# A change to a kernel

A Trainium2 kernel in raw Bass. Each change is traced through the code before it is run; then its result is given, and at the end why.

## The reference

~~~python
import numpy as np
import jax
import jax.numpy as jnp
def _softmax(x, axis=-1):
    return jax.nn.softmax(x, axis=axis)
def _gelu(x):
    return jax.nn.gelu(x, approximate=True)
def _silu(x):
    return jax.nn.silu(x)
def _sigmoid(x):
    return jax.nn.sigmoid(x)
def _layernorm(x, axis=-1, eps=1e-05):
    m = jnp.mean(x, axis=axis, keepdims=True)
    v = jnp.var(x, axis=axis, keepdims=True)
    return (x - m) / jnp.sqrt(v + eps)
def _scatter_add(tgt, idx, src, axis=0):
    return tgt.at[idx].add(src)
def _segment_sum(src, seg, n):
    return jax.ops.segment_sum(src, seg, n)
kernel_name = 'mk_adj_resnorm_d1_adj_r2_f619af'
def setup_inputs(seed: int=0):
    np.random.seed(seed)
    _w = jnp.asarray
    def _rec_inputs():
        import jax
        import jax.numpy as jnp
        _gk = jax.random.key(seed)
        x = -0.0002928 + 1 * jax.random.normal(jax.random.fold_in(_gk, 1), (8, 1024, 128), jnp.float32)
        _w = (1.0 + jnp.arange(1024, dtype=jnp.float32)) ** (-0.5)
        _w = _w / _w.mean()
        _pij = jnp.clip(0.015625 * _w[:, None] * _w[None, :], 0.0, 1.0)
        _a = jax.random.uniform(jax.random.fold_in(_gk, 2), (8, 1024, 1024)) < _pij
        adj = _a.astype(jnp.int32)
        return (x, adj)
    x, adj = _rec_inputs()
    def _L0_gnn_setup():
        import jax, jax.numpy as jnp
        import numpy as np
        B, N, D_IN, D_OUT, R = (8, 1024, 128, 128, 4)
        key = jax.random.key(seed)
        k1, k2, k3, k4 = jax.random.split(key, 4)
        x = jax.random.normal(k1, (B, N, D_IN), dtype=jnp.float32)
        adj = jnp.zeros((1,), dtype=jnp.float32)
        relation = jax.random.randint(k2, (B, N, N), 0, R + 1, dtype=jnp.int32)
        weight = jax.random.normal(k3, (R, D_IN, D_OUT), dtype=jnp.float32) * 0.05
        bias = jax.random.normal(k4, (D_OUT,), dtype=jnp.float32) * 0.05
        return {'x': x, 'adj': adj, 'relation': relation, 'weight': weight, 'bias': bias}
    _L0_gnn_all = _L0_gnn_setup()
    _L0_gnn_in = {k: v for k, v in _L0_gnn_all.items() if k in ('adj', 'weight', 'bias')}
    del _L0_gnn_all
    return {'x': x, 'adj': adj, 'L0_gnn_adj': _L0_gnn_in['adj'], 'L0_gnn_weight': _L0_gnn_in['weight'], 'L0_gnn_bias': _L0_gnn_in['bias']}
def reference(x, adj, L0_gnn_adj, L0_gnn_weight, L0_gnn_bias):
    import jax
    import jax.numpy as jnp
    def _L0_gnn_ref(x, adj, relation, weight, bias):
        import jax, jax.numpy as jnp
        import numpy as np
        B, N, D_IN, D_OUT, R = (8, 1024, 128, 128, 4)
        rel_ids = jnp.arange(1, weight.shape[0] + 1, dtype=relation.dtype)
        masks = (relation[None] == rel_ids[:, None, None, None]).astype(x.dtype)
        h = jnp.einsum('rbnm,bmd->rbnd', masks, x)
        y = jnp.einsum('rbnd,rdo->bno', h, weight)
        return y + bias
    x = _layernorm(x + _L0_gnn_ref(x, L0_gnn_adj, adj, L0_gnn_weight, L0_gnn_bias), axis=-1)
    return x
_drawn_inputs = setup_inputs
def setup_inputs(seed=0):
    import zlib
    import numpy as np
    out = dict(_drawn_inputs(seed))
    spreads = {}
    factors = {}
    for name, (base, spread) in spreads.items():
        noise = np.random.default_rng([zlib.crc32(name.encode()), seed]).standard_normal(out[name].shape)
        drawn = base * np.exp(spread * noise) if base else spread * noise
        out[name] = jnp.asarray(drawn.astype(out[name].dtype))
    for name, factor in factors.items():
        out[name] = (out[name] * factor).astype(out[name].dtype)
    return out
~~~

## The kernel

This version passes the check below.

~~~python
import concourse.bass as bass
from concourse import mybir
from contextlib import ExitStack
WORD = 4
CH = 4
SET = 60.0
CAP = 2.0
FULL = 2048.5
TOP_BITS = 0xFFFFF000
def relational_layer(nc, x, adj, weight, bias, out):
    fp32, fp32r, bf16 = mybir.dt.float32, mybir.dt.float32r, mybir.dt.bfloat16
    code = mybir.dt.float8e5
    i32, u32, u8 = mybir.dt.int32, mybir.dt.uint32, mybir.dt.uint8
    ALU, ACT, AX = mybir.AluOpType, mybir.ActivationFunctionType, mybir.AxisListType
    B, N, D = x.shape
    R = weight.shape[0]
    P = 128
    TILES = N // P
    J = N // (WORD * P)
    O = TILES // CH
    OP = O * P
    HT = 2 * O
    UNITS = CH * B
    HALVES = 2 * B
    NADJ = 8
    NX = 4
    NMASK = 4
    NMT = 4
    NTOTAL = 3
    NBANK = 3
    NTP = 3
    NY = 2
    BANK = 512
    EPS = 1e-5
    LAST = B - 1
    PARTS = (0, 32, 64)
    x_p = x.rearrange("b (p t) d -> b p (t d)", p=P)
    out_p = out.rearrange("b (p t) d -> b p (t d)", p=P)
    adj_p = adj.rearrange("b (p c o) m -> b c p (o m)", p=P, c=CH)
    ctx = ExitStack()
    with ctx:
        def sb(name, shape, dt):
            return ctx.enter_context(nc.sbuf_tensor(name, shape, dt))
        def pb(name, shape, dt):
            return ctx.enter_context(nc.psum_tensor(name, shape, dt))
        def sem(name):
            return ctx.enter_context(nc.semaphore(name))
        adj_sb = sb("adj_sb", [P, NADJ, O * N], i32)
        mask = sb("mask", [P, NMASK, O * N], u8)
        maskT = sb("maskT", [P, NMT, J, WORD, OP], fp32r)
        counts = sb("counts", [P, UNITS], fp32)
        x_sb = sb("x_sb", [P, NX, TILES, D], fp32)
        x_top = sb("x_top", [P, TILES, D], u32)
        x_hi = sb("x_hi", [P, 2, TILES, D], fp32r)
        x_lo = sb("x_lo", [P, 2, TILES, D], fp32r)
        h_sb = sb("h_sb", [P, 2, HT, P], fp32)
        w_sb = sb("w_sb", [P, R, D], fp32)
        bias_rows = sb("bias_rows", [P, D], fp32)
        bias_rest = sb("bias_rest", [P, D], fp32)
        bias_fine = sb("bias_fine", [P, D], fp32)
        bias_parts = sb("bias_parts", [P, D], bf16)
        spread = sb("spread", [P, P], bf16)
        identity = sb("identity", [P, P], fp32)
        ones = sb("ones", [P, P], fp32)
        power = sb("power", [P, TILES], fp32)
        eps = sb("eps", [P, TILES], fp32)
        total = sb("total", [P, NTOTAL, TILES, D], fp32)
        stats = sb("stats", [P, 2, TILES, 6], fp32)
        mean_var = sb("mean_var", [P, 2, TILES, 2], fp32)
        var_eps = sb("var_eps", [P, 2, TILES], fp32)
        minus_mean = sb("minus_mean", [P, 2, TILES], fp32)
        scale = sb("scale", [P, 2, TILES], fp32)
        shift = sb("shift", [P, 2, TILES], fp32)
        out_sb = sb("out_sb", [P, B, TILES, D], fp32)
        above = sb("above", [P, 2], fp32)
        warm = sb("warm", [P, BANK], bf16)
        scratch = sb("scratch", [P, R * CH + 2], fp32)
        act_scratch = sb("act_scratch", [P, R * CH + 1], fp32)
        flag = sb("flag", [1, 1], i32)
        h_all = adj_sb[:, CH:CH + 2].rearrange("d n w -> d (n w)").bitcast(fp32).rearrange(
            "d (r t p) -> d r t p", r=R, t=TILES)
        h_ps = pb("h_ps", [P, NBANK, BANK], fp32)
        y_ps = pb("y_ps", [P, NY, HT, D], fp32)
        tp_ps = pb("tp_ps", [P, NTP, BANK], fp32)
        weights_loaded = sem("weights_loaded")
        bias_cleared = sem("bias_cleared")
        bias_loaded = sem("bias_loaded")
        bias_split = sem("bias_split")
        const_set = sem("const_set")
        warm_set = sem("warm_set")
        scratch_set = sem("scratch_set")
        x_loaded = [sem(f"x_loaded{s}") for s in range(NX)]
        adj_loaded = [sem(f"adj_loaded{s}") for s in range(NADJ)]
        masked = sem("masked")
        turned = sem("turned")
        expanded = sem("expanded")
        topped = sem("topped")
        hi_made = sem("hi_made")
        lo_made = sem("lo_made")
        multiplied = sem("multiplied")
        h_copied = sem("h_copied")
        projected = sem("projected")
        added = sem("added")
        measured = sem("measured")
        aggregated = sem("aggregated")
        var_ready = sem("var_ready")
        negated = sem("negated")
        scaled = sem("scaled")
        shifted = sem("shifted")
        normed = sem("normed")
        act_normed = sem("act_normed")
        stored = sem("stored")
        flag_step = sem("flag_step")
        flag_counted = sem("flag_counted")
        flag_ready = sem("flag_ready")
        g_loaded = sem("g_loaded")
        g_topped = sem("g_topped")
        g_split = sem("g_split")
        g_masked = sem("g_masked")
        g_turned = sem("g_turned")
        g_expanded = sem("g_expanded")
        g_multiplied = sem("g_multiplied")
        g_h_copied = sem("g_h_copied")
        g_projected = sem("g_projected")
        g_added = sem("g_added")
        g_measured = sem("g_measured")
        g_aggregated = sem("g_aggregated")
        g_var_ready = sem("g_var_ready")
        g_scaled = sem("g_scaled")
        g_normed = sem("g_normed")
        g_stored = sem("g_stored")
        ALL = slice(0, TILES)
        HALF = [slice(0, HT), slice(HT, TILES)]
        QUARTER = [slice(c * O, (c + 1) * O) for c in range(CH)]
        def flat(tiles):
            return tiles.rearrange("p t d -> p (t d)")
        def upper(values):
            return values.bitcast(bf16).rearrange("p (d two) -> p two d", two=2)[:, 1, :]
        def load_adj(eng, b, ch, slot, done):
            eng.dma_start(adj_sb[:, slot], adj_p[b, ch]).then_inc(done, 16)
        def load_x(eng, b, slot, done):
            eng.dma_start(flat(x_sb[:, slot]), x_p[b]).then_inc(done, 16)
        def store(eng, b, place, tiles, done):
            eng.dma_start(out_p[b][:, tiles.start * D:tiles.stop * D], flat(out_sb[:, place, tiles])).then_inc(done, 16)
        def take_top(x_slot, done):
            nc.vector.tensor_scalar(flat(x_top[:, :]), flat(x_sb[:, x_slot]).bitcast(u32), TOP_BITS, None,
                                    ALU.bitwise_and).then_inc(done, 1)
        def take_lo(eng, x_slot, slot, done):
            eng.tensor_tensor(flat(x_lo[:, slot]), flat(x_sb[:, x_slot]), flat(x_top[:, :]).bitcast(fp32),
                              ALU.subtract).then_inc(done, 1)
        def turn_words(of, bank, done):
            words = of.bitcast(fp32).rearrange("p (o k j) -> p o j k", o=O, j=J)
            for j in range(J):
                for o in range(O):
                    place = (j * O + o) * P
                    last = nc.tensor.transpose(tp_ps[:, bank, place:place + P], words[:, o, j], identity[:, :])
            last.then_inc(done, 1)
        def turned_codes(bank):
            return tp_ps[:, bank].bitcast(code).rearrange("k (j q e) -> k j e q", j=J, e=WORD)
        def part_products(part, slot, places, bank, first, last_part):
            n = (places.stop - places.start) * OP
            for t in range(TILES):
                last = nc.tensor.matmul(h_ps[:, bank, 0:n], (x_hi, x_lo)[part][:, slot, t, :],
                                        maskT[:, places, t // WORD, t % WORD, :],
                                        start=(first and t == 0), stop=(last_part and t == TILES - 1))
            return last
        def spread_bias(y, tiles):
            n = tiles.stop - tiles.start
            nc.tensor.matmul(y[:, 0:n, :], spread[:, :], bias_parts[:, :].unsqueeze(1).to_broadcast([P, n, D]),
                             start=True, stop=False)
        def project(h_of, y, relations, tiles, done, by):
            for n, s in enumerate(range(tiles.start, tiles.stop)):
                for r in range(relations):
                    last = nc.tensor.matmul(y[:, n, :], h_of(r)[:, s], w_sb[:, r, :], start=False,
                                            stop=(r == relations - 1 and s == tiles.stop - 1))
            last.then_inc(done, by)
        def measure_rows(slot, place, tiles, done, by):
            for s in range(tiles.start, tiles.stop):
                last = nc.vector.bn_stats(stats[:, slot, s, :], total[:, place, s, :])
            last.then_inc(done, by)
        def aggregate_rows(slot, tiles, done, by):
            for s in range(tiles.start, tiles.stop):
                last = nc.vector.bn_aggr(mean_var[:, slot, s, :], stats[:, slot, s, :])
            last.then_inc(done, by)
        def lift_variance(slot, tiles, done, by):
            n = tiles.stop - tiles.start
            nc.vector.tensor_tensor(var_eps[:, slot, tiles], mean_var[:, slot, tiles, 1], eps[:, 0:n], ALU.add).then_inc(done, by)
        def row_scales(slot, tiles, done, by):
            nc.gpsimd.tensor_tensor(scale[:, slot, tiles], var_eps[:, slot, tiles], power[:, tiles], ALU.pow).then_inc(done, by)
        def normalize(b, slot, place, tiles, done, by):
            for s in tiles:
                last = nc.vector.scalar_tensor_tensor(out_sb[:, b, s, :], total[:, place, s, :], mean_var[:, slot, s, 0:1],
                                                      scale[:, slot, s:s + 1].to_broadcast([P, D]), ALU.subtract, ALU.mult)
            last.then_inc(done, by)
        block = ctx.enter_context(nc.Block())
        @block.sync
        def _(sp):
            def load_unit(u):
                if u >= NADJ:
                    sp.wait_ge(masked, u - NADJ + 1)
                load_adj(sp, u // CH, u % CH, u % NADJ, adj_loaded[u % NADJ])
            def load_batch(b):
                if b >= NX:
                    sp.wait_ge(added, CH * (b - NX + 1))
                load_x(sp, b, b % NX, x_loaded[b % NX])
            load_unit(0)
            load_batch(0)
            for u in range(1, UNITS):
                load_unit(u)
                if u % CH == (2 if u >= CH else 3) and u // CH + 1 < B:
                    load_batch(u // CH + 1)
            for b in range(LAST):
                sp.wait_ge(normed, CH * (b + 1))
                sp.wait_ge(act_normed, CH * (b + 1))
                store(sp, b, b, ALL, stored)
            sp.wait_ge(normed, CH * LAST + 2)
            sp.wait_ge(act_normed, CH * LAST + 2)
            store(sp, LAST, LAST, HALF[0], stored)
            for c in range(2):
                sp.wait_ge(normed, CH * LAST + 3 + c)
                sp.wait_ge(act_normed, CH * LAST + 3)
                store(sp, LAST, LAST, QUARTER[2 + c], stored)
            sp.wait_ge(flag_ready, 1)
            again = sp.value_load(flag[0:1, 0:1], min_val=0, max_val=P)
            sp.wait_ge(stored, 16 * (LAST + 3))
            with sp.If(again > 0):
                sp.dma_start(w_sb[:, 1:R, :], weight[1:R].rearrange("r d o -> d r o")).then_inc(weights_loaded, 16)
                sp.sem_inc(g_stored, 16)
                with sp.Fori(0, B) as b:
                    sp.wait_ge(g_stored, 16 * (b + 1))
                    load_x(sp, b, 0, g_loaded)
                    for ch in range(CH):
                        load_adj(sp, b, ch, ch, g_loaded)
                    sp.wait_ge(g_normed, b + 1)
                    store(sp, b, 0, ALL, g_stored)
                sp.wait_ge(g_stored, 16 * (B + 1))
            sp.end_ifs()
        @block.gpsimd
        def _(pool):
            nc.gpsimd.memset(warm[:, :], 0.0).then_inc(warm_set, 1)
            nc.gpsimd.memset(bias_rows[:, :], 0.0).then_inc(bias_cleared, 1)
            nc.gpsimd.memset(ones[:, :], 1.0).then_inc(const_set, 1)
            pool.wait_ge(const_set, 1)
            nc.gpsimd.affine_select(identity[:, :], ones[:, :], [[-1, P]], ALU.is_equal, 0.0, base=0,
                                    channel_multiplier=1).then_inc(const_set, 1)
            nc.gpsimd.memset(power[:, :], -0.5).then_inc(const_set, 1)
            nc.gpsimd.memset(eps[:, :], EPS).then_inc(const_set, 1)
            nc.gpsimd.memset(spread[:, :], 1.0).then_inc(const_set, 1)
            nc.gpsimd.memset(bias_parts[:, :], 0.0).then_inc(bias_split, 1)
            def split_bias():
                pool.wait_ge(bias_loaded, 16 * len(PARTS))
                nc.gpsimd.tensor_tensor(bias_rest[:, :], bias_rows[:, :], upper(bias_rows[:, :]),
                                        ALU.subtract).then_inc(bias_split, 1)
                pool.wait_ge(bias_split, 2)
                nc.gpsimd.tensor_tensor(bias_fine[:, :], bias_rest[:, :], upper(bias_rest[:, :]),
                                        ALU.subtract).then_inc(bias_split, 1)
            def hi(b):
                pool.wait_ge(topped, b + 1)
                if b >= 2:
                    pool.wait_ge(multiplied, CH * (b - 1))
                nc.gpsimd.tensor_copy(flat(x_hi[:, b % 2]), flat(x_top[:, :]).bitcast(fp32)).then_inc(hi_made, 1)
            def lo(b):
                take_lo(nc.gpsimd, b % NX, b % 2, lo_made)
            def scales(b, tiles, count, by):
                pool.wait_ge(var_ready, count)
                if b >= 2:
                    pool.wait_ge(normed, CH * (b - 1))
                    pool.wait_ge(act_normed, CH * (b - 1))
                nc.gpsimd.tensor_scalar(minus_mean[:, b % 2, tiles], mean_var[:, b % 2, tiles, 0], -1.0, 0.0,
                                        ALU.mult, ALU.add).then_inc(negated, by)
                row_scales(b % 2, tiles, scaled, by)
                pool.wait_ge(scaled, count)
                pool.wait_ge(negated, count)
                nc.gpsimd.tensor_tensor(shift[:, b % 2, tiles], minus_mean[:, b % 2, tiles], scale[:, b % 2, tiles],
                                        ALU.mult).then_inc(shifted, by)
            def scales_half(hf):
                scales(hf // 2, HALF[hf % 2], 2 * (hf + 1), 2)
            hi(0)
            split_bias()
            for b in range(B):
                if b + 1 < B:
                    hi(b + 1)
                if b >= 1:
                    scales_half(2 * b - 1)
                if b + 1 < B:
                    lo(b + 1)
                scales_half(2 * b)
            scales(LAST, QUARTER[2], 2 * (HALVES - 1) + 1, 1)
            pool.wait_ge(var_ready, 2 * HALVES)
            row_scales(LAST % 2, QUARTER[3], scaled, 1)
            pool.wait_ge(flag_ready, 1)
            again = pool.value_load(flag[0:1, 0:1], min_val=0, max_val=P)
            with pool.If(again > 0):
                with pool.Fori(0, B) as b:
                    pool.wait_ge(g_topped, b + 1)
                    take_lo(nc.gpsimd, 0, 0, g_split)
                    nc.gpsimd.tensor_copy(flat(x_hi[:, 0]), flat(x_top[:, :]).bitcast(fp32)).then_inc(g_split, 1)
                    pool.wait_ge(g_var_ready, b + 1)
                    row_scales(0, ALL, g_scaled, 1)
            pool.end_ifs()
        @block.scalar
        def _(act):
            def expand(u):
                act.wait_ge(turned, u + 1)
                if u >= NMT:
                    act.wait_ge(multiplied, u - NMT + 1)
                nc.scalar.activation(maskT[:, u % NMT], turned_codes(u % NTP), ACT.Copy,
                                     accum_out=counts[:, u:u + 1]).then_inc(expanded, 1)
            def copy_half(hf):
                act.wait_ge(multiplied, 2 * (hf + 1))
                if hf >= 2:
                    act.wait_ge(projected, 2 * (hf - 1))
                nc.scalar.activation(h_sb[:, hf % 2].rearrange("d t p -> d (t p)"), h_ps[:, hf % NBANK],
                                     ACT.Copy).then_inc(h_copied, 2)
            def copy_quarter(hf, c):
                act.wait_ge(multiplied, 2 * hf + c + 1)
                if hf >= 2:
                    act.wait_ge(projected, 2 * (hf - 1))
                nc.scalar.activation(h_sb[:, hf % 2, QUARTER[c]].rearrange("d t p -> d (t p)"),
                                     h_ps[:, (hf + c) % NBANK, 0:OP], ACT.Copy).then_inc(h_copied, 1)
            def finish(b, tiles, count, by):
                act.wait_ge(shifted, count)
                for s in tiles:
                    last = nc.scalar.activation(out_sb[:, b, s, :], total[:, b % NTOTAL, s, :], ACT.Identity,
                                                bias=shift[:, b % 2, s:s + 1], scale=scale[:, b % 2, s:s + 1])
                last.then_inc(act_normed, by)
            def finish_half(hf):
                finish(hf // 2, range(HT * (hf % 2) + 1, HT * (hf % 2) + HT, O), 2 * (hf + 1), 2)
            act.wait_ge(bias_cleared, 1)
            for q in PARTS:
                act.dma_start(bias_rows[q:q + 1, :], bias.unsqueeze(0)).then_inc(bias_loaded, 16)
            act.dma_start(w_sb[:, 0, :], weight[0]).then_inc(weights_loaded, 16)
            expand(0)
            expand(1)
            copy_quarter(0, 0)
            expand(2)
            copy_quarter(0, 1)
            expand(3)
            expand(4)
            copy_half(1)
            expand(5)
            for hf in range(2, HALVES - 1):
                if hf > 2:
                    copy_half(hf - 1)
                expand(2 * hf + 2)
                expand(2 * hf + 3)
                if hf >= 3:
                    finish_half(hf - 3)
            copy_half(HALVES - 2)
            finish_half(HALVES - 4)
            copy_quarter(HALVES - 1, 0)
            finish_half(HALVES - 3)
            copy_quarter(HALVES - 1, 1)
            finish_half(HALVES - 2)
            finish(LAST, (HT + 1,), 2 * (HALVES - 1) + 1, 1)
            act.wait_ge(scratch_set, 1)
            act.wait_ge(flag_ready, 1)
            again = act.value_load(flag[0:1, 0:1], min_val=0, max_val=P)
            with act.If(again > 0):
                with act.Fori(0, B) as b:
                    for r in range(R):
                        for half in range(2):
                            for ch in (2 * half, 2 * half + 1):
                                k = CH * R * b + CH * r + ch
                                act.wait_ge(g_turned, k + 1)
                                if r > 0:
                                    act.wait_ge(g_multiplied, 2 * R * b + 2 * r + half - 1)
                                nc.scalar.copy(act_scratch[:, CH * r + ch + 1:CH * r + ch + 2], act_scratch[:, 0:1])
                                nc.scalar.activation(maskT[:, ch], turned_codes(ch % NTP), ACT.Copy).then_inc(g_expanded, 1)
                            act.wait_ge(g_multiplied, 2 * R * b + 2 * r + half + 1)
                            nc.scalar.copy(h_all[:, r, HALF[half]].rearrange("d t p -> d (t p)"),
                                           h_ps[:, half]).then_inc(g_h_copied, 1)
            act.end_ifs()
        @block.vector
        def _(dve):
            nc.vector.memset(act_scratch[:, :], 0.0).then_inc(scratch_set, 1)
            def convert(u):
                dve.wait_ge(adj_loaded[u % NADJ], 16 * (u // NADJ + 1))
                if u >= NMASK:
                    dve.wait_ge(turned, u - NMASK + 1)
                nc.vector.tensor_scalar(mask[:, u % NMASK], adj_sb[:, u % NADJ].bitcast(u32), CAP, SET,
                                        ALU.min, ALU.mult).then_inc(masked, 1)
            def top(b):
                dve.wait_ge(x_loaded[b % NX], 16 * (b // NX + 1))
                if b >= 1:
                    dve.wait_ge(hi_made, b)
                    dve.wait_ge(lo_made, b)
                take_top(b % NX, topped)
            def add(b, y, tiles, count, by):
                dve.wait_ge(projected, count)
                if b >= NTOTAL:
                    dve.wait_ge(act_normed, CH * (b - NTOTAL + 1))
                nc.vector.tensor_tensor(total[:, b % NTOTAL, tiles], y, x_sb[:, b % NX, tiles], ALU.add).then_inc(added, by)
            def measure(b, tiles, count, by):
                dve.wait_ge(added, count)
                measure_rows(b % 2, b % NTOTAL, tiles, measured, by)
            def variances(b, tiles, count, by):
                if count == 2:
                    dve.wait_ge(const_set, 5)
                dve.wait_ge(measured, count)
                aggregate_rows(b % 2, tiles, aggregated, by)
                dve.wait_ge(aggregated, count)
                lift_variance(b % 2, tiles, var_ready, by)
            def finish(b, tiles, count, by):
                dve.wait_ge(scaled, count)
                normalize(b, b % 2, b % NTOTAL, tiles, normed, by)
            def add_half(hf):
                add(hf // 2, y_ps[:, hf % NY], HALF[hf % 2], 2 * (hf + 1), 2)
            def measure_half(hf):
                if hf >= 4:
                    dve.wait_ge(shifted, 2 * (hf - 3))
                measure(hf // 2, HALF[hf % 2], 2 * (hf + 1), 2)
                variances(hf // 2, HALF[hf % 2], 2 * (hf + 1), 2)
            def finish_half(hf):
                finish(hf // 2, range(HT * (hf % 2), HT * (hf % 2) + HT, O), 2 * (hf + 1), 2)
            def add_quarter(c):
                add(LAST, y_ps[:, (1 + c) % NY, 0:O], QUARTER[2 + c], 2 * (HALVES - 1) + c + 1, 1)
            def measure_quarter(c):
                count = 2 * (HALVES - 1) + c + 1
                measure(LAST, QUARTER[2 + c], count, 1)
                variances(LAST, QUARTER[2 + c], count, 1)
            def finish_quarter(c, tiles):
                finish(LAST, tiles, 2 * (HALVES - 1) + c + 1, 1)
            def find_others():
                dve.wait_ge(expanded, UNITS)
                nc.vector.reduce_max(above[:, 0:1], counts[:, :], AX.X).then_inc(flag_step, 1)
                dve.wait_ge(flag_step, 1)
                nc.vector.tensor_scalar(above[:, 1:2], above[:, 0:1], FULL, None, ALU.is_gt).then_inc(flag_step, 1)
            def place_bias():
                dve.wait_ge(bias_split, 3)
                for q, part in zip(PARTS, (bias_rows, bias_rest, bias_fine)):
                    last = nc.vector.tensor_copy(bias_parts[q:q + 1, :], upper(part[q:q + 1, :]))
                last.then_inc(bias_split, 1)
            convert(0)
            top(0)
            dve.wait_ge(topped, 1)
            take_lo(nc.vector, 0, 0, lo_made)
            convert(1)
            convert(2)
            place_bias()
            convert(3)
            top(1)
            convert(4)
            convert(5)
            for hf in range(1, HALVES - 1):
                for u in (2 * hf + 4, 2 * hf + 5):
                    if u < UNITS:
                        convert(u)
                if hf % 2 == 0 and hf // 2 + 1 < B:
                    top(hf // 2 + 1)
                add_half(hf - 1)
                measure_half(hf - 1)
                if hf >= 2:
                    finish_half(hf - 2)
            find_others()
            add_half(HALVES - 2)
            measure_half(HALVES - 2)
            finish_half(HALVES - 3)
            dve.wait_ge(flag_counted, 1)
            nc.vector.tensor_copy(flag[:, :], tp_ps[0:1, 0, 0:1]).then_inc(flag_ready, 1)
            add_quarter(0)
            measure_quarter(0)
            finish_half(HALVES - 2)
            add_quarter(1)
            measure_quarter(1)
            finish_quarter(0, (HT,))
            finish_quarter(1, (HT + O, HT + O + 1))
            dve.wait_ge(flag_ready, 1)
            again = dve.value_load(flag[0:1, 0:1], min_val=0, max_val=P)
            with dve.If(again > 0):
                with dve.Fori(0, B) as b:
                    dve.wait_ge(g_loaded, 16 * (1 + CH) * (b + 1))
                    nc.vector.memset(scratch[:, 0:1], 0.0)
                    take_top(0, g_topped)
                    for r in range(R):
                        for ch in range(CH):
                            if r > 0:
                                dve.wait_ge(g_turned, CH * R * b + CH * r + ch - CH + 1)
                                nc.vector.memset(scratch[:, CH * r + ch:CH * r + ch + 1], 0.0)
                            nc.vector.tensor_scalar(mask[:, ch], adj_sb[:, ch], float(r + 1), SET, ALU.is_equal,
                                                    ALU.mult).then_inc(g_masked, 1)
                    dve.wait_ge(g_projected, 2 * (b + 1))
                    for half in range(2):
                        last = nc.vector.tensor_tensor(total[:, 0, HALF[half]], y_ps[:, half], x_sb[:, 0, HALF[half]], ALU.add)
                    last.then_inc(g_added, 1)
                    dve.wait_ge(g_added, b + 1)
                    measure_rows(0, 0, ALL, g_measured, 1)
                    dve.wait_ge(g_measured, b + 1)
                    nc.vector.memset(scratch[:, R * CH:R * CH + 1], 0.0)
                    aggregate_rows(0, ALL, g_aggregated, 1)
                    dve.wait_ge(g_aggregated, b + 1)
                    lift_variance(0, ALL, g_var_ready, 1)
                    dve.wait_ge(g_scaled, b + 1)
                    normalize(0, 0, 0, range(TILES), g_normed, 1)
            dve.end_ifs()
        @block.tensor
        def _(pe):
            def turn(u):
                pe.wait_ge(masked, u + 1)
                if u >= NTP:
                    pe.wait_ge(expanded, u - NTP + 1)
                turn_words(mask[:, u % NMASK], u % NTP, turned)
            def project_half(hf):
                if hf >= NY:
                    pe.wait_ge(added, 2 * (hf - NY + 1))
                spread_bias(y_ps[:, hf % NY], HALF[0])
                pe.wait_ge(h_copied, 2 * (hf + 1))
                project(lambda r: h_sb[:, hf % 2], y_ps[:, hf % NY], 1, HALF[0], projected, 2)
            def project_quarter(hf, c):
                pe.wait_ge(added, 2 * (hf - 1 + c))
                spread_bias(y_ps[:, (1 + c) % NY], QUARTER[0])
                pe.wait_ge(h_copied, 2 * hf + c + 1)
                project(lambda r: h_sb[:, hf % 2], y_ps[:, (1 + c) % NY], 1, QUARTER[c], projected, 1)
            def hi_products(hf):
                b = hf // 2
                place = 2 * hf % NMT
                pe.wait_ge(expanded, 2 * hf + 2)
                pe.wait_ge(hi_made, b + 1)
                if hf >= NBANK:
                    pe.wait_ge(h_copied, 2 * (hf - NBANK + 1))
                part_products(0, b % 2, slice(place, place + 2), hf % NBANK, True, False)
            def lo_products(hf):
                b = hf // 2
                place = 2 * hf % NMT
                pe.wait_ge(lo_made, b + 1)
                part_products(1, b % 2, slice(place, place + 2), hf % NBANK, False, True).then_inc(multiplied, 2)
            def hi_quarter(hf, c):
                place = (2 * hf + c) % NMT
                pe.wait_ge(expanded, 2 * hf + c + 1)
                pe.wait_ge(hi_made, hf // 2 + 1)
                part_products(0, hf // 2 % 2, slice(place, place + 1), (hf + c) % NBANK, True, False)
            def lo_quarter(hf, c):
                place = (2 * hf + c) % NMT
                pe.wait_ge(lo_made, hf // 2 + 1)
                part_products(1, hf // 2 % 2, slice(place, place + 1), (hf + c) % NBANK, False, True).then_inc(multiplied, 1)
            def keep_warm(times):
                for _ in range(times):
                    nc.tensor.matmul(h_ps[:, NBANK - 1, :], warm[:, 0:P], warm[:, :], start=True, stop=True)
            pe.wait_ge(warm_set, 1)
            keep_warm(12)
            pe.wait_ge(const_set, 5)
            turn(0)
            keep_warm(8)
            hi_quarter(0, 0)
            turn(1)
            lo_quarter(0, 0)
            turn(2)
            hi_quarter(0, 1)
            lo_quarter(0, 1)
            turn(3)
            pe.wait_ge(weights_loaded, 16)
            pe.wait_ge(bias_split, 4)
            project_half(0)
            keep_warm(4)
            hi_products(1)
            turn(4)
            lo_products(1)
            turn(5)
            project_half(1)
            turn(6)
            for hf in range(2, HALVES - 1):
                hi_products(hf)
                if 2 * hf + 3 < UNITS:
                    turn(2 * hf + 3)
                if hf > 2:
                    project_half(hf - 1)
                lo_products(hf)
                if 2 * hf + 4 < UNITS:
                    turn(2 * hf + 4)
            hi_quarter(HALVES - 1, 0)
            project_half(HALVES - 2)
            lo_quarter(HALVES - 1, 0)
            hi_quarter(HALVES - 1, 1)
            pe.wait_ge(flag_step, 2)
            nc.tensor.matmul(tp_ps[0:1, 0, 0:1], above[:, 1:2], ones[:, 0:1], start=True, stop=True).then_inc(flag_counted, 1)
            project_quarter(HALVES - 1, 0)
            lo_quarter(HALVES - 1, 1)
            project_quarter(HALVES - 1, 1)
            pe.wait_ge(flag_ready, 1)
            again = pe.value_load(flag[0:1, 0:1], min_val=0, max_val=P)
            with pe.If(again > 0):
                pe.wait_ge(weights_loaded, 32)
                with pe.Fori(0, B) as b:
                    for r in range(R):
                        for half in range(2):
                            for ch in (2 * half, 2 * half + 1):
                                k = CH * R * b + CH * r + ch
                                pe.wait_ge(g_masked, k + 1)
                                if ch >= NTP:
                                    pe.wait_ge(g_expanded, k - NTP + 1)
                                elif r > 0:
                                    pe.wait_ge(g_expanded, k - ch)
                                turn_words(mask[:, ch], ch % NTP, g_turned)
                            pe.wait_ge(g_split, 2 * (b + 1))
                            pe.wait_ge(g_expanded, CH * R * b + CH * r + 2 * half + 2)
                            if r > 0:
                                pe.wait_ge(g_h_copied, 2 * R * b + 2 * r + half - 1)
                            part_products(0, 0, slice(2 * half, 2 * half + 2), half, True, False)
                            part_products(1, 0, slice(2 * half, 2 * half + 2), half, False, True).then_inc(g_multiplied, 1)
                    pe.wait_ge(g_h_copied, 2 * R * (b + 1))
                    for half in range(2):
                        spread_bias(y_ps[:, half], HALF[0])
                        project(lambda r: h_all[:, r], y_ps[:, half], R, HALF[half], g_projected, 1)
            pe.end_ifs()
_INS = ['x', 'adj', 'L0_gnn_weight', 'L0_gnn_bias']
def kernel(**inputs):
    import numpy as _np
    import concourse.bacc as _bacc
    from concourse import mybir as _mybir
    from concourse.bass_utils import run_bass_kernel_spmd as _run
    nc = _bacc.Bacc("TRN2", target_bir_lowering=False, num_devices=1)
    arrays, args = {}, []
    for name in _INS:
        a = _np.ascontiguousarray(inputs[name])
        arrays[f"in_{name}_dram"] = a
        args.append(nc.dram_tensor(f"in_{name}_dram", a.shape, _mybir.dt.from_np(a.dtype), kind="ExternalInput").ap())
    x = inputs['x']
    out = nc.dram_tensor("out_0_dram", x.shape, _mybir.dt.from_np(_np.dtype(x.dtype)), kind="ExternalOutput").ap()
    relational_layer(nc, *args, out)
    r = _run(nc, [arrays], core_ids=[0])
    return r.results[0]["out_0_dram"]
~~~

## The check

Each version is built for the chip and then run in the instruction-level simulator with its race detector on. The run must end, and the outputs must be finite and agree with the reference within bounds. A version can fail by a data race, a semaphore race, a deadlock, NaN or inf, wrong values, a read of memory that it has not written, or a refusal by the build. The simulator fills memory that was never written with NaN and refuses most reads of bytes that still belong to an earlier tile.

## Change 1, to the kernel above

~~~diff
--- before.py
+++ after.py
@@ -50,7 +50,8 @@
         maskT = sb("maskT", [P, NMT, J, WORD, OP], fp32r)
         counts = sb("counts", [P, UNITS], fp32)
         x_sb = sb("x_sb", [P, NX, TILES, D], fp32)
-        x_top = sb("x_top", [P, TILES, D], u32)
+        low_bits = sb("low_bits", [P, 2 * TILES * D], u32)
+        low_most = sb("low_most", [P, 1], fp32)
         x_hi = sb("x_hi", [P, 2, TILES, D], fp32r)
         x_lo = sb("x_lo", [P, 2, TILES, D], fp32r)
         h_sb = sb("h_sb", [P, 2, HT, P], fp32)
@@ -94,7 +95,7 @@
         masked = sem("masked")
         turned = sem("turned")
         expanded = sem("expanded")
-        topped = sem("topped")
+        low_found = sem("low_found")
         hi_made = sem("hi_made")
         lo_made = sem("lo_made")
         multiplied = sem("multiplied")
@@ -114,7 +115,7 @@
         flag_counted = sem("flag_counted")
         flag_ready = sem("flag_ready")
         g_loaded = sem("g_loaded")
-        g_topped = sem("g_topped")
+        g_hi_made = sem("g_hi_made")
         g_split = sem("g_split")
         g_masked = sem("g_masked")
         g_turned = sem("g_turned")
@@ -142,11 +143,8 @@
             eng.dma_start(flat(x_sb[:, slot]), x_p[b]).then_inc(done, 16)
         def store(eng, b, place, tiles, done):
             eng.dma_start(out_p[b][:, tiles.start * D:tiles.stop * D], flat(out_sb[:, place, tiles])).then_inc(done, 16)
-        def take_top(x_slot, done):
-            nc.vector.tensor_scalar(flat(x_top[:, :]), flat(x_sb[:, x_slot]).bitcast(u32), TOP_BITS, None,
-                                    ALU.bitwise_and).then_inc(done, 1)
         def take_lo(eng, x_slot, slot, done):
-            eng.tensor_tensor(flat(x_lo[:, slot]), flat(x_sb[:, x_slot]), flat(x_top[:, :]).bitcast(fp32),
+            eng.tensor_tensor(flat(x_lo[:, slot]), flat(x_sb[:, x_slot]), flat(x_hi[:, slot]).bitcast(fp32),
                               ALU.subtract).then_inc(done, 1)
         def turn_words(of, bank, done):
             words = of.bitcast(fp32).rearrange("p (o k j) -> p o j k", o=O, j=J)
@@ -255,11 +253,15 @@
                 nc.gpsimd.tensor_tensor(bias_fine[:, :], bias_rest[:, :], upper(bias_rest[:, :]),
                                         ALU.subtract).then_inc(bias_split, 1)
             def hi(b):
-                pool.wait_ge(topped, b + 1)
-                if b >= 2:
+                pool.wait_ge(x_loaded[b % NX], 16 * (b // NX + 1))
+                if b == 1:
+                    pool.wait_ge(lo_made, 1)
+                else:
                     pool.wait_ge(multiplied, CH * (b - 1))
-                nc.gpsimd.tensor_copy(flat(x_hi[:, b % 2]), flat(x_top[:, :]).bitcast(fp32)).then_inc(hi_made, 1)
+                nc.gpsimd.tensor_copy(flat(x_hi[:, b % 2]), flat(x_sb[:, b % NX])).then_inc(hi_made, 1)
             def lo(b):
+                pool.wait_ge(hi_made, b + 1)
+                pool.wait_ge(masked, 2 * CH * b - 2)
                 take_lo(nc.gpsimd, b % NX, b % 2, lo_made)
             def scales(b, tiles, count, by):
                 pool.wait_ge(var_ready, count)
@@ -275,15 +277,13 @@
                                         ALU.mult).then_inc(shifted, by)
             def scales_half(hf):
                 scales(hf // 2, HALF[hf % 2], 2 * (hf + 1), 2)
-            hi(0)
             split_bias()
             for b in range(B):
                 if b + 1 < B:
                     hi(b + 1)
+                    lo(b + 1)
                 if b >= 1:
                     scales_half(2 * b - 1)
-                if b + 1 < B:
-                    lo(b + 1)
                 scales_half(2 * b)
             scales(LAST, QUARTER[2], 2 * (HALVES - 1) + 1, 1)
             pool.wait_ge(var_ready, 2 * HALVES)
@@ -292,9 +292,8 @@
             again = pool.value_load(flag[0:1, 0:1], min_val=0, max_val=P)
             with pool.If(again > 0):
                 with pool.Fori(0, B) as b:
-                    pool.wait_ge(g_topped, b + 1)
+                    pool.wait_ge(g_hi_made, b + 1)
                     take_lo(nc.gpsimd, 0, 0, g_split)
-                    nc.gpsimd.tensor_copy(flat(x_hi[:, 0]), flat(x_top[:, :]).bitcast(fp32)).then_inc(g_split, 1)
                     pool.wait_ge(g_var_ready, b + 1)
                     row_scales(0, ALL, g_scaled, 1)
             pool.end_ifs()
@@ -380,12 +379,15 @@
                     dve.wait_ge(turned, u - NMASK + 1)
                 nc.vector.tensor_scalar(mask[:, u % NMASK], adj_sb[:, u % NADJ].bitcast(u32), CAP, SET,
                                         ALU.min, ALU.mult).then_inc(masked, 1)
-            def top(b):
-                dve.wait_ge(x_loaded[b % NX], 16 * (b // NX + 1))
-                if b >= 1:
-                    dve.wait_ge(hi_made, b)
-                    dve.wait_ge(lo_made, b)
-                take_top(b % NX, topped)
+            def find_low_bits():
+                dve.wait_ge(hi_made, 2)
+                nc.vector.tensor_scalar(low_bits[:, :], x_hi[:, :].rearrange("p s t d -> p (s t d)").bitcast(u32), ~TOP_BITS & 0xFFFFFFFF, None,
+                                        ALU.bitwise_and).then_inc(low_found, 1)
+                dve.wait_ge(low_found, 1)
+                nc.vector.reduce_max(low_most[:, :], low_bits[:, :], AX.X).then_inc(low_found, 1)
+                dve.wait_ge(low_found, 2)
+                nc.vector.tensor_tensor(eps[:, :], eps[:, :], low_most[:, :].to_broadcast([P, TILES]), ALU.add).then_inc(low_found, 1)
+                dve.wait_ge(low_found, 3)
             def add(b, y, tiles, count, by):
                 dve.wait_ge(projected, count)
                 if b >= NTOTAL:
@@ -397,6 +399,8 @@
             def variances(b, tiles, count, by):
                 if count == 2:
                     dve.wait_ge(const_set, 5)
+                if count == 2:
+                    find_low_bits()
                 dve.wait_ge(measured, count)
                 aggregate_rows(b % 2, tiles, aggregated, by)
                 dve.wait_ge(aggregated, count)
@@ -432,22 +436,20 @@
                     last = nc.vector.tensor_copy(bias_parts[q:q + 1, :], upper(part[q:q + 1, :]))
                 last.then_inc(bias_split, 1)
             convert(0)
-            top(0)
-            dve.wait_ge(topped, 1)
+            dve.wait_ge(x_loaded[0], 16)
+            nc.vector.tensor_copy(flat(x_hi[:, 0]), flat(x_sb[:, 0])).then_inc(hi_made, 1)
+            dve.wait_ge(hi_made, 1)
             take_lo(nc.vector, 0, 0, lo_made)
             convert(1)
             convert(2)
             place_bias()
             convert(3)
-            top(1)
             convert(4)
             convert(5)
             for hf in range(1, HALVES - 1):
                 for u in (2 * hf + 4, 2 * hf + 5):
                     if u < UNITS:
                         convert(u)
-                if hf % 2 == 0 and hf // 2 + 1 < B:
-                    top(hf // 2 + 1)
                 add_half(hf - 1)
                 measure_half(hf - 1)
                 if hf >= 2:
@@ -471,7 +473,7 @@
                 with dve.Fori(0, B) as b:
                     dve.wait_ge(g_loaded, 16 * (1 + CH) * (b + 1))
                     nc.vector.memset(scratch[:, 0:1], 0.0)
-                    take_top(0, g_topped)
+                    nc.vector.tensor_copy(flat(x_hi[:, 0]), flat(x_sb[:, 0])).then_inc(g_hi_made, 1)
                     for r in range(R):
                         for ch in range(CH):
                             if r > 0:
@@ -591,7 +593,7 @@
                                 elif r > 0:
                                     pe.wait_ge(g_expanded, k - ch)
                                 turn_words(mask[:, ch], ch % NTP, g_turned)
-                            pe.wait_ge(g_split, 2 * (b + 1))
+                            pe.wait_ge(g_split, b + 1)
                             pe.wait_ge(g_expanded, CH * R * b + CH * r + 2 * half + 2)
                             if r > 0:
                                 pe.wait_ge(g_h_copied, 2 * R * b + 2 * r + half - 1)
~~~

### Trace

1. The hunks in order.
- `x_top` is replaced by `low_bits` [P, 2048] u32 and `low_most` [P, 1] fp32.
- `topped` becomes `low_found`; `g_topped` becomes `g_hi_made`.
- `take_top` is removed; `take_lo` subtracts `x_hi[:, slot]` viewed as fp32.
- Pool `hi(b)` copies `x_sb` into `x_hi` (fp32r), waiting on `x_loaded` and on `lo_made` or `multiplied`; `lo(b)` gains waits on `hi_made` and `masked >= 2*CH*b - 2`.
- Pool order: `hi(0)` is gone; `lo(b+1)` moves directly after `hi(b+1)`.
- Pool fallback: waits on `g_hi_made`; one `g_split` increment per trip.
- DVE `top` is replaced by `find_low_bits`: reads both `x_hi` slots, writes `low_bits`, `low_most`, `eps`.
- `variances` calls it at `count == 2`.
- DVE makes `x_hi[:, 0]` and `x_lo[:, 0]`; the `top` calls are gone.
- DVE fallback copies into `x_hi[:, 0]`; PE waits `g_split >= b + 1`.

2. The new wait in `lo(b)`: `pool.wait_ge(masked, 2 * CH * b - 2)`. With CH = 4 the target is 8b - 2. `masked` is raised only by `convert(u)`, by 1, for u < UNITS = CH * B = 32, so it ends at 32 at most. The fallback raises `g_masked`, a different semaphore. Targets: lo(1) 6, lo(2) 14, lo(3) 22, lo(4) 30, lo(5) 38, lo(6) 46, lo(7) 54. The targets of lo(5) to lo(7) exceed anything the kernel can count to. The run cannot end; the remaining question is where it first stops.

3. The DVE stream, with HALVES = 16 and hf from 1 to 14. Before the loop: convert 0 to 5, `masked` = 6. Trip hf issues convert(2hf+4), convert(2hf+5), `add_half(hf-1)`, `measure_half(hf-1)`, and for hf >= 2 `finish_half(hf-2)`. `masked` is 8 after the converts of hf = 1, 10 after hf = 2, 12 after hf = 3, 14 after hf = 4 (u = 12, 13).

4. The Pool stream: `split_bias`, hi(1), lo(1), `scales_half(0)`, hi(2), lo(2), `scales_half(1)`, `scales_half(2)`, hi(3), and so on. Can lo(1) pass? It needs `masked >= 6`. convert(4) waits `turned >= 1`, convert(5) waits `turned >= 2`; `turn(0)` and `turn(1)` on PE need `masked` 1 and 2, and `hi_quarter(0, 0)` between them needs `expanded >= 1` and `hi_made >= 1`, which DVE gives before convert(1). `place_bias` waits `bias_split >= 3`, which `split_bias` gives as Pool's first step after the constants. So `masked` reaches 6 and lo(1) runs: `hi_made` = 2, `lo_made` = 2.

5. `scales_half(0)` waits `var_ready >= 2`, from `measure_half(0)` in DVE trip hf = 1. That needs `projected >= 2` (`project_half(0)`, reachable) and, in `find_low_bits`, `hi_made >= 2`, met in step 4. It runs and `scaled` = 2. hi(2) waits `x_loaded[2] >= 16` and `multiplied >= 4`. `load_batch(2)` follows `load_unit(6)` on SP with no wait; `multiplied` reaches 4 at `lo_products(1)`, which needs `lo_made >= 1`. hi(2) runs and `hi_made` = 3.

6. Can lo(2) pass? It waits `masked >= 14`, that is convert(13) in DVE trip hf = 4. To get there DVE must pass trip hf = 3, which ends in `finish_half(1)` with `dve.wait_ge(scaled, count)`, count = 2 * (1 + 1) = 4. `scaled` goes from 2 to 4 only in `scales_half(1)`, which the new order places after lo(2) on Pool. Pool waits for `masked` = 14, DVE stops at `masked` = 12 at most, and it needs `scaled` = 4 from Pool. That is a cycle.

7. DVE in fact stops earlier in trip hf = 3. `add_half(2)` waits `projected >= 6`, from `project_half(2)` in PE trip hf = 3, after `lo_products(2)` in PE trip hf = 2, which has `pe.wait_ge(lo_made, b + 1)` with b = 1, target 2. That is met by lo(1), so `project_half(2)` is reachable: `hi_products(3)` needs `expanded >= 8`, `turn(9)` needs `masked >= 10`. The opening sentence of this step is therefore wrong: DVE does pass `add_half(2)` and `measure_half(2)` and stops at `finish_half(1)`, `masked` = 12. PE then stops in trip hf = 4, where `lo_products(4)` needs `lo_made >= 3`. The cycle of step 6 holds on every schedule.

8. Is a race met before the stop? `find_low_bits` reads `x_hi[:, 0]` and `x_hi[:, 1]`. Slot 0 was written by DVE and waited on by `dve.wait_ge(hi_made, 1)`; slot 1 is covered by `hi_made >= 2`. The next write of slot 0 is hi(2) on Pool, which follows `scales_half(0)` and its wait `var_ready >= 2`; that increment comes from `lift_variance`, issued after `dve.wait_ge(low_found, 3)`, so the read has completed. The `eps` update follows `const_set >= 5` and precedes `lift_variance` by the same `low_found` wait. `low_bits` and `low_most` are each written before their first read, with waits 1 and 2.

9. Two engines now raise `hi_made` and `lo_made`. Can a wait be met by the wrong increment? hi(1) waits `lo_made >= 1`, raised by DVE's `take_lo`, which sits after `dve.wait_ge(hi_made, 1)`. Pool's first `hi_made` increment therefore follows DVE's. Pool's first `lo_made` increment in lo(1) follows the same wait on `lo_made >= 1`. The counts are unambiguous.

10. Writes of `x_lo` and `x_hi` against PE reads. hi(2) waits `multiplied >= 4`, the completion of both halves of batch 0; the Trainium skill's page on TensorE states that matmuls complete in program order, so the earlier hi products are done as well. DVE's read of `x_hi[:, 0]` in `take_lo` is covered by `lo_made >= 1`. lo(b) reads what hi(b) wrote on the same partitions after `pool.wait_ge(hi_made, b + 1)`. The slot `x_sb[:, 0]` is not reloaded before `added >= 4`, after Pool's position at the stop matters no more.

11. Operands and space. SBUF grows by 8 KiB minus 4 KiB, plus 4 bytes. Per partition: `adj_sb` 64 KiB, `mask` 8, `maskT` 32, `x_sb` 16, `low_bits` 8, `x_hi` 8, `x_lo` 8, `h_sb` 4, `w_sb` 2, `total` 12, `out_sb` 32, together 194 KiB, plus about 5 KiB of small tensors: about 199 KiB against about 208 KiB usable. It fits. The `bitwise_and` runs u32 to u32 in SBUF on VectorE. `reduce_max` converts u32 input to fp32, exact for 12-bit values. How a copy into fp32r rounds, and whether the builder objects to viewing an fp32r tensor as u32 or fp32, the Trainium skill does not say. If the copy kept the low bits, `eps` would gain up to 4095 and the values would be wrong, but outputs are compared only after a finished run.

12. The fallback is not reached. Its counts agree: one `g_split` increment per trip against `b + 1`.

13. Ranking. The cycle between lo(2) on Pool (`masked >= 14`) and `finish_half(1)` on DVE (`scaled >= 4`) is certain on every schedule, and lo(5) could never be met in any case. No race or unwritten read was found ahead of it. A refusal over the fp32r views is possible but not shown by the printed lines. The forecast is a deadlock.

Verdict before the run: it deadlocks (chance of passing: 1 in 100).

### Result

The version deadlocked.

~~~text
DeadlockException: Deadlock detected!
simulate(): machine quiescent with 26 timeline(s) still parked — deadlock:
  core 0 I-1541: parked on SemWait { wait: SyncWait { sync_type: semaphore, id: 124, ant_name: Some("lo_made"), wait_mode: sem_ge_imm, wait_value: Some(3), wait_reg: None }, receive_overhead_ns: 29 }
  core 0 I-239: parked on SemWait { wait: SyncWait { sync_type: semaphore, id: 119, ant_name: Some("masked"), wait_mode: sem_ge_imm, wait_value: Some(14), wait_reg: None }, receive_overhead_ns: 35 }
  core 0 I-468: parked on SemWait { wait: SyncWait { sync_type: semaphore, id: 134, ant_name: Some("shifted"), wait_mode: sem_ge_imm, wait_value: Some(4), wait_reg: None }, receive_overhead_ns: 8 }
[cut]
~~~

## Trying a fix

Step 6 found this: `masked` 14 is Pool's `lo(2)`, `shifted` 4 is ACT's `finish_half(1)`, `lo_made` 3 is PE's `lo_products(4)`. The printed part stops before DVE's likely `scaled` wait. The target must grow by CH per batch, four converts each; `CH * b + 2` keeps 6.

~~~diff
--- before.py
+++ after.py
@@ -262,5 +262,5 @@
             def lo(b):
                 pool.wait_ge(hi_made, b + 1)
-                pool.wait_ge(masked, 2 * CH * b - 2)
+                pool.wait_ge(masked, CH * b + 2)
                 take_lo(nc.gpsimd, b % NX, b % 2, lo_made)
             def scales(b, tiles, count, by):
~~~

Targets become 6, 10, up to 30, under 32. `convert(4b + 1)` sits in DVE trip 2b - 2; the preceding trip needs at most `scales_half(2b - 5)`, which Pool has issued before `lo(b)`. Its `turned` count needs only earlier `lo_made` values, so no cycle remains. Increments of `masked` come from DVE alone. The risk is the value check: if the fp32r copy left low bits, `find_low_bits` would raise `eps`. Chance of passing: 85 in 100.

The patched version passed the check.

The run confirms that the check passes with targets 6 to 30; the patched version was not run on a chip. The patch cures the cycle and adds no order: it keeps the change, giving up only the later start that the old targets asked of `lo(b)`, which reads no mask. No other place needs mending. "The target must grow by CH per batch" is too strong: a constant target of 6 would also be reached, and `lo(b)` needs no wait on `masked` for its data. The DVE wait was a guess at a left-out line.

## Why change 1 failed

The rule comes from the code: a wait must be met by increments that do not depend on later work of the waiting engine. Here `lo(2)` waits for `masked` 14, while DVE cannot pass `masked` 12 before `scales_half(1)`, which Pool issues behind `lo(2)`. The original `lo` had no wait on `masked`, and in the loop `lo(b + 1)` followed `scales_half(2 * b - 1)`. The new order alone is harmless, since the patched version keeps it.

A chip would hang too: the Trainium skill's "Debugging Trainium Hangs" names unsatisfiable semaphore waits as a cause.

The trace in hindsight. The forecast before the run was right, and step 6 decided it. Step 7 opens falsely with "DVE in fact stops earlier in trip hf = 3", as the step itself then says. The last sentence of step 10 reads as if the reload of `x_sb[:, 0]` came too late to matter; `load_batch(4)` is issued before the stop, once `added` reaches 4 in DVE trip hf = 2, and it is safe because only DVE has read that slot. The targets 38, 46 and 54 of step 2 become 22, 26 and 30 in the patched version. The doubts of step 11 are settled for the build and the simulator: the fp32r views were accepted, and the patched version keeps `find_low_bits` with outputs within bounds.

To carry over. When a change adds a counted semaphore wait or moves a step earlier in an engine's stream, compute the target for the first trips and the last and compare it with the total number of increments. Then check that the instruction that supplies the count does not sit behind a wait on work the waiting engine issues later.
